# A change to a kernel

A Trainium2 kernel in raw Bass. Each change is traced through the code before it is run; then its result is given, and at the end why.

## The inputs

From the reference program:

~~~python
kernel_name = 'mk_xattn_ffn_d2_seqx_r8_13cc3f'
~~~

The reference program's inputs, by name, type and shape:

~~~text
x: float32 [16, 128, 256]
ctx_512: float32 [16, 128, 64]
L0_xattn_Wq: float32 [2048, 256]
L0_xattn_w_kc_q: float32 [16, 128, 192]
L0_xattn_w_kc_kv: float32 [16, 128, 64]
L0_xattn_W_qr: float32 [16, 192, 64]
L0_xattn_W_kr: float32 [16, 64, 64]
L0_xattn_Wo: float32 [256, 2048]
L0_ffn_gate_w: float32 [256, 8]
L0_ffn_fc1_w: float32 [8, 256, 256]
L0_ffn_fc1_b: float32 [8, 256]
L0_ffn_fc2_w: float32 [8, 256, 256]
L0_ffn_fc2_b: float32 [8, 256]
L0_ffn_alpha: float32 [8]
L1_xattn_Wq: float32 [256, 256]
L1_xattn_Wkv_expand: float32 [512, 64]
L1_xattn_Wout: float32 [256, 256]
L1_ffn_w_gate: float32 [704, 256]
L1_ffn_w_up: float32 [704, 256]
L1_ffn_w_down: float32 [256, 704]
L1_ffn_up_reorder_index: int32 [256]
L1_ffn_down_reorder_index: int32 [704]
~~~

## The kernel

This version passes the check below. Parts that the changes do not touch are left out, as marked.

~~~python
from contextlib import ExitStack
import numpy as np
import concourse.bass as bass
from concourse import mybir
ALU = mybir.AluOpType
ACT = mybir.ActivationFunctionType
AX = mybir.AxisListType
F32 = mybir.dt.float32
BF16 = mybir.dt.bfloat16
U32 = mybir.dt.uint32
F32R = mybir.dt.float32r
P = 128
NB = 16
D = 256
DC = D // P
DCTX = 64
H0, K0, DQ0, R0 = 16, 128, 192, 64
HALF = DQ0 // 2
NPAIR = H0 // 2
NE, TOPK = 8, 2
INTER = 256
IC = INTER // P
H1, HD1 = 16, 16
V1 = HD1 + 1
FF = 704
FCH = [(c * P, min(P, FF - c * P)) for c in range(-(-FF // P))]
# ... lines 27 to 32 stand in the diff
GB2 = 4
T2 = GB2 * P
NG2 = NB // GB2
SIGN_EXP = 0x7F800000
ROUND_FP8 = 1.5 * 2.0 ** 20
def build(nc, a, out):
    with ExitStack() as ctx:
        def sb(name, shape, dt=F32):
            return ctx.enter_context(nc.sbuf_tensor(name, shape, dt))
        def sem(name):
            return ctx.enter_context(nc.semaphore(name))
# ... lines 44 to 57 left out
        logits = sb("logits", [P, NB, NE])
        gatew = sb("gatew", [P, DC, NE])
        ropek_c = sb("ropek_c", [P, DCTX])
        ropek_s = sb("ropek_s", [P, DCTX])
# ... lines 62 to 68 stand in the diff
            wc_hi = sb1("wc_hi", [P, DC, H0, DQ0], F32R)
            wc_lo = sb1("wc_lo", [P, DC, H0, DQ0], F32R)
            wqk = sb1("wqk", [HALF, H0, 2, R0])
            wvo = sb1("wvo", [P, NPAIR, D])
            kvT = sb1("kvT", [P, NB * P])
            kvaug = sb1("kvaug", [P, NB, DCTX + 1])
            rope_c = sb1("rope_c", [HALF, 2, GB, P])
            rope_s = sb1("rope_s", [HALF, 2, GB, P])
        with ExitStack() as second:
            def sb2(name, shape):
                return second.enter_context(nc.sbuf_tensor(name, shape, F32R))
            fc1_hi, fc1_lo = sb2("fc1_hi", [P, NE, DC, INTER]), sb2("fc1_lo", [P, NE, DC, INTER])
# ... lines 81 to 83 left out
        wgu_lo = sb("wgu_lo", [P, DC, 2 * FF], F32R)
        wd_hi = sb("wd_hi", [P, NF, D], F32R)
        wd_lo = sb("wd_lo", [P, NF, D], F32R)
        wqm_hi = sb("wqm_hi", [P, DC, DC, 2, P], F32R)
# ... lines 88 to 95 stand in the diff
                v = region[0:parts, at:at + (n + 1) // 2].bitcast(BF16)
                v = v[:, 0:n]
            else:
                v = region[0:parts, at:at + n]
            names = "abcd"[:len(shape)]
            if len(shape) > 1:
                v = v.rearrange(f"p ({' '.join(names)}) -> p {' '.join(names)}",
                                **{k: s for k, s in zip(names[1:], shape[1:])})
            return v
        raw = arena
        r_wq = carve(raw, 0, P, [H0, D])
        r_wkcq = carve(raw, 4096, P, [H0, DQ0])
# ... lines 108 to 112 left out
        kvd = carve(raw, 16384, P, [NB, 2, DCTX])
# ... lines 114 to 123 left out
        xn2 = carve(raw, 15632, P, [GB, D])
        ctxhT = carve(raw, 16144, P, [NPAIR, GT])
# ... lines 126 to 158 stand in the diff
        sx_all = carve(late, 2560, P, [NB])
        st5 = carve(late, 2576, P, [6])
# ... lines 161 to 171 stand in the diff
        tm = carve(raw, 2816, P, [FF])
        qt = carve(raw, 3520, P, [2, FF], BF16)
        sxg = carve(raw, 4224, P, [4])
        st = carve(raw, 4228, P, [4, 2])
        ps = ctx.enter_context(nc.psum_tensor("ps", [P, 8, 512], F32))
        def bank(i):
# ... lines 178 to 184 stand in the diff
        dve_step = sem("dve_step")
        act_step = sem("act_step")
        pool_step = sem("pool_step")
        ln_stats, ln_rstd = sem("ln_stats"), sem("ln_rstd")
        kv_ready = sem("kv_ready")
# ... lines 190 to 199 stand in the diff
        s_mm, s_max, s_exp = sem("s_mm"), sem("s_max"), sem("s_exp")
        t_mm, t_out = sem("t_mm"), sem("t_out")
        o_mm, o_out = sem("o_mm"), sem("o_out")
        u_mm, u_out = sem("u_mm"), sem("u_out")
        y_mm, y_add = sem("y_mm"), sem("y_add")
        l_stats, l_rstd, l_xn, l_mm, l_out = (sem("l_stats"), sem("l_rstd"), sem("l_xn"), sem("l_mm"),
                                              sem("l_out"))
        g_mm, g_out = sem("g_mm"), sem("g_out")
        ld_2, ld_3, ld_i, ld_g = sem("ld_2"), sem("ld_3"), sem("ld_i"), sem("ld_g")
        ld_d = sem("ld_d")
        gate_exp, gate_max, comb_ready = sem("gate_exp"), sem("gate_max"), sem("comb_ready")
        h_mm, h_out, f_mm, f_acc, f_cp = sem("h_mm"), sem("h_out"), sem("f_mm"), sem("f_acc"), sem("f_cp")
        n_a, n_stats, n_eps, n_rstd, n_xn, n_mm, n_out = (sem("n_a"), sem("n_stats"), sem("n_eps"), sem("n_rstd"),
                                                          sem("n_xn"), sem("n_mm"), sem("n_out"))
        w3_ready, v3_mm, v3_out = sem("w3_ready"), sem("v3_mm"), sem("v3_out")
# ... lines 215 to 220 left out
        pad_set = sem("pad_set")
# ... lines 222 to 234 left out
        def wait(eng, s, v):
            if isinstance(v, int) and v <= 0:
                return
            eng.wait_ge(s, v)
# ... lines 239 to 275 left out
        QB, BB, SB, TB, OB, MB = (0, 1), 2, 3, 5, 6, 7
        FIRST = [("ctx", kvaug[:, :, 0:DCTX]), ("ropek_c", ropek_c[:]), ("ropek_s", ropek_s[:]), ("ident", ident[:])]
        WEIGHTS2 = [("L0_xattn_W_qr", r_wqrT), ("L0_xattn_W_kr", r_wkrT), ("L0_xattn_w_kc_kv", r_wkckv),
                    ("L0_xattn_Wo", r_woT)]
        CONSTS = [("rope_c", rope_c[:]), ("rope_s", rope_s[:]), ("L0_ffn_gate_w", gatew[:]),
                  ("identb", identb[:]), ("mask", mask[:])]
# ... lines 282 to 311 stand in the diff
        def uses(n, split):
# ... lines 313 to 327 left out
        def turned(u):
            if u < 4 * DC:
                j, hc, part = u // 4, u // 2 % DC, u % 2
                at, n = (0, 512) if part == 0 else (512, FF - 512)
                cols = slice(j * FF + at, j * FF + at + n)
# ... lines 333 to 338 left out
        LAST_ROWS = FCH[-1][1]
        last_turn = (wd_hi[0:LAST_ROWS, NF - 1], wd_lo[0:LAST_ROWS, NF - 1], bank(7)[0:LAST_ROWS, D:2 * D])
        @block.tensor
        def _(pe):
            mm = nc.tensor.matmul
# ... lines 344 to 347 left out
            pe.wait_ge(ld_ctx, 16 * len(FIRST))
            for n, (kind, m) in enumerate(PREP):
# ... lines 350 to 353 left out
                if kind == "x":
                    pe.wait_ge(xn_ready, GB * (m + 1))
                    for k in range(GB):
                        for c in range(DC):
                            last = nc.tensor.transpose(to[:, c, k * P:(k + 1) * P],
# ... lines 359 to 365 stand in the diff
                    pe.wait_ge(ld_w2, 16 * len(WEIGHTS2))
                    for k in range(4):
                        h = 8 * (m // 2) + m % 2 + 2 * k
                        r = slice(64 * (h % 2), 64 * (h % 2) + 64)
# ... lines 370 to 377 left out
                else:
                    pe.wait_ge(kv_ready, 2)
# ... lines 380 to 384 left out
            pe.wait_ge(ld_c, 16 * len(CONSTS))
# ... lines 386 to 502 left out
            def body(g, i):
# ... lines 504 to 509 left out
                transpose_c(g, i)
# ... lines 511 to 517 stand in the diff
                    return
                grp, e = s
                if e == 0:
                    wait(pe, h_out, grp)
                elif e == 1:
                    wait(pe, n_out, grp)
# ... lines 524 to 530 stand in the diff
                        last = nc.tensor.transpose(bank(0)[0:NE, b * P:(b + 1) * P], combg[:, b, :], ident[:])
                else:
                    for m in range(IC):
# ... lines 534 to 538 left out
            def down(g, i):
# ... lines 540 to 544 left out
                if e == BIAS_AT:
# ... lines 546 to 555 stand in the diff
                            h = (e % 2, m, slice(b * P, (b + 1) * P))
                            last = mm3(o, hT_hi[:, *h], hT_lo[:, *h], fc2_hi[:, e, m, :], fc2_lo[:, e, m, :],
                                       m == 0, m == IC - 1)
                last.then_inc(f_mm, 1)
            def next_x(g, i):
# ... lines 561 to 565 left out
                if not isinstance(g, int) or g < NG2:
                    pe.wait_ge(h_hi, IC * NE * (grp + 2))
                else:
                    pe.wait_ge(n_out, grp + 1)
                for c in range(DC):
                    for b in range(GB2):
# ... lines 572 to 592 stand in the diff
                    return
                grp, u = s[0], i % 8
                half = 2 * grp + i // 8
                wait(pe, pj_out, 3 * half + u)
# ... lines 597 to 606 left out
            def scores3(g, i):
# ... lines 608 to 611 left out
                f, half, b, w = STEPS3 * grp + k, 2 * grp + k // 8, k // 4 % 2, k % 4
                if k % 8 == 0:
                    pe.wait_ge(pj_out, 3 * half + 3)
# ... lines 615 to 650 left out
            def turn_weights(g, i):
# ... lines 652 to 655 left out
                if i < 4 * DC:
                    j, hc, part = i // 4, i // 2 % DC, i % 2
# ... lines 658 to 662 left out
                else:
                    for q in range(2):
                        at, n = FCH[2 * (i - 4 * DC) + q]
# ... lines 666 to 707 left out
            def gate_up(g, i):
# ... lines 709 to 715 left out
                for o in range(4):
# ... lines 717 to 719 left out
                    cols = slice(o * (FF // 2), (o + 1) * (FF // 2))
# ... lines 721 to 757 left out
        def _(act):
            def copy(o, i):
# ... lines 760 to 770 stand in the diff
            barrier(act, 1)
# ... lines 772 to 784 left out
            def probs_out(g, i):
# ... lines 786 to 792 left out
                copy(probT[:, p % 2].rearrange("p k t -> p (k t)"), bank(TB)).then_inc(t_out, 1)
            def ctx_out(g, i):
# ... lines 795 to 802 left out
                copy(ctxhT[:, p, :], bank(MB)[:, 0:GT]).then_inc(u_out, 1)
            def close_group(g, i):
# ... lines 805 to 808 left out
                if i == L_AT:
                    act.wait_ge(l_mm, grp + 1)
                    src = bank(MB).rearrange("p (c t) -> p c t", c=DC)
                    act.wait_ge(l_lo, grp + 1)
                    copy(xgT[:, :, :], src)
                    copy(xn_hi[:, :, bass.ds(grp * GT, GT)], src).then_inc(l_out, 1)
# ... lines 815 to 818 left out
            def q_out(g, i):
# ... lines 820 to 826 left out
                copy(qT[:, p % 2, :], bank(BB)[:, 0:GT]).then_inc(b_out, 1)
            def group_kv(g, i):
# ... lines 829 to 833 left out
                copy(kvTg, kvT[:, bass.ds(grp * GT, GT)]).then_inc(kv_copied, 1)
# ... lines 835 to 841 left out
            pipeline(act, NG, NPAIR, body)
# ... lines 843 to 852 stand in the diff
            def gelu(g, i):
                s = stage(g, i, 0, STEPS2, NG2)
# ... lines 855 to 859 left out
                if e == BIAS_AT:
                    wait(act, f_mm, n - NE)
                    copy(combT, bank(0)[0:NE, :]).then_inc(h_out, 1)
                    return
                wait(act, f_mm, n - 1 if e >= 2 else n - 2)
                for m in range(IC):
                    wait(act, h_lo, IC * (NE * grp + e - 1) + m + 1)
                    nc.scalar.activation(hT[:, m, :], bank(2 * (e % 2) + m), ACT.Gelu, bias=fc1b[:, e, m:m + 1])
# ... lines 868 to 874 stand in the diff
                    return
                grp = s[0]
                act.wait_ge(n_mm, grp + 1)
# ... lines 878 to 897 stand in the diff
                    return
                grp, u = s[0], i % 8
                half = 2 * grp + i // 8
                act.wait_ge(pj_mm, 3 * half + u + 1)
                wait(act, s3_mm, 8 * (half - 1))
                dst = k3[:, i // 8] if u == 2 else q3[:, i // 8, u]
                copy(dst.rearrange("p c t -> p (c t)"), bank(6)).then_inc(pj_out, 1)
# ... lines 905 to 916 left out
            def weights_hi(g, i):
# ... lines 918 to 920 left out
                hi, _, src = turned(i)
                if i == W_TURNS - 1:
                    copy(hi, src)
                    hi, _, src = last_turn
                copy(hi, src).then_inc(w4_hi, 1)
            def ctx_out3(g, i):
# ... lines 927 to 932 left out
                copy(ctx3T.rearrange("p c t -> p (c t)"), bank(7)[:, 0:D]).then_inc(u3_out, 1)
# ... lines 934 to 940 left out
            def x_turned(g, i):
# ... lines 942 to 948 left out
                copy(qxT[:, k % 2].rearrange("p c t -> p (c t)"), bank16(4)[:, 0:D]).then_inc(x5_out, 1)
            def silu(g, i):
# ... lines 951 to 959 left out
                nc.scalar.activation(tsl.rearrange("p (k n) -> p k n", k=2), ps[:, 0:2, 0:FF // 2], ACT.Silu,
                                     scale=sxg[:, k:k + 1]).then_inc(silu_out, 1)
            def scale_t(g, i):
# ... lines 963 to 969 left out
                nc.scalar.activation(tv[:, k % 2, :], tt, ACT.Copy, scale=st[:, k, 1:2]).then_inc(t_scaled, 1)
            def t_turned(g, i):
# ... lines 972 to 979 left out
                copy(qtT[0:LAST_ROWS, NF - 1, :],
                     bank16(5)[0:LAST_ROWS, (NF - 1) * P:NF * P]).then_inc(t5_out, 1)
# ... lines 982 to 988 left out
        def _(dve):
            V = nc.vector
            def step(ins):
# ... lines 992 to 1011 stand in the diff
                last = V.bn_aggr(mv[:, b, :], st6[:, b, :])
            step(last)
            V.tensor_scalar(veps[:], mv[:, :, 1], LN_EPS, None, ALU.add).then_inc(ln_stats, 1)
            dve.wait_ge(ln_rstd, 1)
            def normalise_half(first):
                for b in range(first, first + NB // 2):
                    V.tensor_scalar(xn_all[:, b % (NB // 2), :], x[:, b, :], mv[:, b, 0:1], rstd[:, b:b + 1],
                                    ALU.subtract, ALU.mult).then_inc(xn_ready, 1)
# ... lines 1020 to 1022 left out
            for n in range(len(PREP)):
                if is_split(n):
                    dve.wait_ge(prep_hi, uses(n, True))
                    src, hi, lo = prep_out(n)
                    V.tensor_tensor(lo, src, hi.bitcast(F32), ALU.subtract).then_inc(prep_lo, 1)
            barrier(dve, 1)
            dve.wait_ge(ld_c, 16 * len(CONSTS))
            rc = rope_c[:].rearrange("p a b t -> p (a b t)")
            rs = rope_s[:].rearrange("p a b t -> p (a b t)")
            def rope(g, i, h):
# ... lines 1033 to 1041 left out
                V.tensor_tensor(t2[:, h, :], q, rs, ALU.mult).then_inc(q_scaled, 1)
# ... lines 1043 to 1053 left out
            def normalise(g, i):
# ... lines 1055 to 1062 left out
                V.reciprocal(rsum[:, p % 2, :], o[:, :, DCTX]).then_inc(norm_r, 1)
# ... lines 1064 to 1069 left out
            def close_group(g, i):
# ... lines 1071 to 1076 left out
                V.tensor_tensor(xg, xg, bank(MB).rearrange("p (b d) -> p b d", b=GB), ALU.add).then_inc(y_add, 1)
# ... lines 1078 to 1093 left out
            def body(g, i):
                rope(g, i, 0)
                row_max(g, i)
                rope(g, i, 1)
                normalise(g, i)
# ... lines 1099 to 1105 stand in the diff
            dve.wait_ge(gate_exp, 1)
            every = [P, NB, NE, NE]
            mine = expl.unsqueeze(3).to_broadcast(every)
# ... lines 1109 to 1114 stand in the diff
            step(V.tensor_scalar(rank, rank, TOPK - 0.5, None, ALU.is_lt))
            step(V.tensor_tensor(rank, rank, expl, ALU.mult))
            step(V.tensor_reduce(lmax, rank, AX.X, ALU.add))
            step(V.reciprocal(lmax, lmax))
# ... lines 1119 to 1122 left out
            def group_comb(g, i):
# ... lines 1124 to 1129 left out
                V.tensor_copy(combg, comb[:, bass.ds(grp * GB2, GB2), :]).then_inc(f_cp, 1)
# ... lines 1131 to 1148 left out
            def layernorm2(g, i):
# ... lines 1150 to 1162 left out
                for b in range(GB2):
                    last = V.tensor_scalar(xn4[:, b, :], x[:, bass.ds(grp * GB2 + b, 1), :]
# ... lines 1165 to 1170 stand in the diff
                    return
# ... lines 1172 to 1174 left out
                tok = bass.ds(s[0] * T2, T2)
                dve.wait_ge(n_hi, s[0] + 1)
# ... lines 1177 to 1185 stand in the diff
                rows, width = w.shape[1], w.shape[2]
                m = wm[:, 0:rows * width].rearrange("p (k d) -> p k d", k=rows)
                if part == 0:
                    step(V.tensor_reduce(ws[:, k], w, AX.X, ALU.max, apply_absolute_value=True))
# ... lines 1190 to 1196 left out
                else:
                    step(V.tensor_tensor(w, w, m, ALU.subtract))
                    last = V.tensor_tensor(w, w, ws[:, k].unsqueeze(2).to_broadcast([P, rows, width]), ALU.mult)
                    if q == 5:
                        last.then_inc(w4_quant, 1)
# ... lines 1202 to 1233 stand in the diff
                    return
# ... lines 1235 to 1240 left out
            def probs_out3(g, i):
# ... lines 1242 to 1248 left out
                V.tensor_copy(probT3[:, k % 2].rearrange("p o t -> p (o t)"), bank(4)).then_inc(t3_out, 1)
            def normalise3(g, i):
# ... lines 1251 to 1257 left out
                V.reciprocal(rsum3, o[:, :, HD1]).then_inc(o3_r, 1)
                dve.wait_ge(o3_r, b + 1)
                V.tensor_tensor(ctx3.rearrange("p (h d) -> p h d", h=H1), o[:, :, 0:HD1],
                                rsum3.unsqueeze(2).to_broadcast([P, H1, HD1]), ALU.mult).then_inc(o3_out, 1)
            def add3(g, i):
# ... lines 1263 to 1268 left out
                V.tensor_tensor(xb, xb, bank(7)[:, D:2 * D], ALU.add).then_inc(y3_add, 1)
            def weights_lo(g, i):
# ... lines 1271 to 1273 left out
                hi, lo, src = turned(i)
                if i == W_TURNS - 1:
                    V.tensor_tensor(lo, src, hi.bitcast(F32), ALU.subtract)
                    hi, lo, src = last_turn
                V.tensor_tensor(lo, src, hi.bitcast(F32), ALU.subtract).then_inc(w4_lo, 1)
# ... lines 1279 to 1319 left out
            def product(g, i, piece):
# ... lines 1321 to 1324 left out
                if piece == 0:
# ... lines 1326 to 1328 left out
                    V.scalar_tensor_tensor(tt.rearrange("p (k n) -> p k n", k=2), ps[:, 2:4, 0:FF // 2],
                                           sxg[:, k:k + 1], tsl.rearrange("p (k n) -> p k n", k=2),
                                           ALU.mult, ALU.mult).then_inc(t_prod, 1)
# ... lines 1332 to 1334 left out
                if piece == 2:
                    dve.wait_ge(t_max, f + 1)
                    V.tensor_scalar(st[:, k, 0:1], st[:, k, 0:1], 1.0 / FP8_MAX, None, ALU.mult).then_inc(t_scale, 1)
                    dve.wait_ge(t_scale, f + 1)
                    V.reciprocal(st[:, k, 1:2], st[:, k, 0:1]).then_inc(t_recip, 1)
            def quantise_t(g, i, piece):
# ... lines 1341 to 1350 left out
                if piece == 1:
                    dve.wait_ge(t_expo, f + 1)
                    V.tensor_scalar(tm, tm, 2.0 ** -6, ROUND_FP8, ALU.max, ALU.mult).then_inc(t_magic, 1)
                if piece == 2:
                    dve.wait_ge(t_magic, f + 1)
                    V.tensor_tensor(v, v, tm, ALU.add).then_inc(t_sum, 1)
                if piece == 3:
                    dve.wait_ge(t_sum, f + 1)
                    wait(dve, t5_mm, f - 1)
                    V.tensor_tensor(qt[:, k % 2, :], v, tm, ALU.subtract).then_inc(t5_q, 1)
# ... lines 1361 to 1369 left out
            def group_scales(g, i):
# ... lines 1371 to 1374 left out
                V.tensor_copy(sxg, sx_all[:, bass.ds(STEPS4 * s[0], STEPS4)]).then_inc(sxg_ready, 1)
# ... lines 1376 to 1386 left out
            pipeline(dve, NG4, STEPS4, body4)
# ... lines 1388 to 1393 stand in the diff
            def add_rope(g, i, h):
# ... lines 1395 to 1406 left out
            def rsqrt_var(g, i):
# ... lines 1408 to 1412 left out
                G.tensor_tensor(veps[:, 0:GB], mv[:, 0:GB, 1], epst[:, 0:GB], ALU.add).then_inc(pool_step, 1)
                pool.wait_ge(pool_step, grp + 1)
                G.tensor_tensor(rstd[:, 0:GB], veps[:, 0:GB], mhalf[:, 0:GB], ALU.pow).then_inc(l_rstd, 1)
            def x_lo(g, i):
# ... lines 1417 to 1419 left out
                if s is None:
                    G.memset(unread_pool[:], 0.0).then_inc(l_lo, 1)
# ... lines 1422 to 1424 left out
                G.tensor_tensor(xn_lo[:, :, tok], xgT, xn_hi[:, :, tok].bitcast(F32), ALU.subtract).then_inc(l_lo, 1)
# ... lines 1426 to 1432 left out
            def rsqrt2(g, i):
# ... lines 1434 to 1437 left out
                wait(pool, n_stats, grp + 1)
# ... lines 1439 to 1457 stand in the diff
                if s is None or i >= NE:
# ... lines 1459 to 1462 left out
                for m in range(IC):
                    pool.wait_ge(h_hi, IC * (NE * grp + e) + m + 1)
                    G.tensor_tensor(hT_lo[:, e % 2, m, :], hT[:, m, :], hT_hi[:, e % 2, m, :].bitcast(F32),
                                    ALU.subtract).then_inc(h_lo, 1)
                if isinstance(g, int):
# ... lines 1468 to 1475 stand in the diff
                s = stage(g, i, Y3, STEPS3, NG3)
# ... lines 1477 to 1480 left out
                G.tensor_tensor(ve5[:, 0:1], mv5[:, 1:2], epst[:, 0:1], ALU.add).then_inc(x5_eps, 1)
                pool.wait_ge(x5_eps, b + 1)
                G.tensor_tensor(ve5[:, 1:2], ve5[:, 0:1], mhalf[:, 0:1], ALU.pow).then_inc(x5_rstd, 1)
# ... lines 1484 to 1489 left out
    return np.repeat(np.sin(f), 2, axis=-1), np.repeat(np.cos(f), 2, axis=-1)
def kernel(**inputs):
# ... lines 1492 to 1496 left out
    def chunks(m):
        return c(m.reshape(-1, P, m.shape[-1]).transpose(1, 0, 2))
    arr = {"x": c(w["x"].transpose(1, 0, 2)), "ctx": c(w["ctx_512"].transpose(1, 0, 2)),
# ... lines 1500 to 1507 left out
    arr["L0_ffn_gate_w"] = chunks(w["L0_ffn_gate_w"])
    arr["L0_ffn_fc1_w"] = c(w["L0_ffn_fc1_w"].reshape(NE, DC, P, INTER).transpose(2, 0, 1, 3))
    arr["L0_ffn_fc2_w"] = c(w["L0_ffn_fc2_w"].reshape(NE, IC, P, D).transpose(2, 0, 1, 3))
# ... lines 1511 to 1517 stand in the diff
    arr["L1_ffn_w_down"] = chunks(w["L1_ffn_w_down"])
    di = w["L1_ffn_down_reorder_index"]
    whole = FF // P * P
# ... lines 1521 to 1542 left out
~~~

## The check

Each version is built for the chip and then run in the instruction-level simulator with its race detector on. The run must end, and the outputs must be finite and agree with the reference within bounds. A version can fail by a data race, a semaphore race, a deadlock, NaN or inf, wrong values, a read of memory that it has not written, or a refusal by the build. The simulator fills memory that was never written with NaN and refuses most reads of bytes that still belong to an earlier tile.

## Change 1, to the kernel above

~~~diff
--- before.py
+++ after.py
@@ -27,6 +27,7 @@
 FP8_MAX = 448.0
 LN_EPS = 1e-5
 MASKED = -3.0e38
+QUERY_SCALE = float(HD1) ** -0.5
 GB = 2
 GT = GB * P
 NG = NB // GB
@@ -62,7 +63,7 @@
         NF = len(FCH)
         idx_a = sb("idx_a", [P, NF - 1], mybir.dt.int32)
         idx_b = sb("idx_b", [FCH[-1][1], 1], mybir.dt.int32)
-        arena = sb("arena", [P, 18976])
+        arena = sb("arena", [P, 19232])
         with ExitStack() as first:
             def sb1(name, shape, dt=F32):
                 return first.enter_context(nc.sbuf_tensor(name, shape, dt))
@@ -88,8 +89,7 @@
         wqm_lo = sb("wqm_lo", [P, DC, DC, 2, P], F32R)
         qxT = sb("qxT", [P, 2, DC, P], F32R)
         qtT = sb("qtT", [P, NF, P], F32R)
-        ctxT = sb("ctxT", [DCTX, NB * P])
-        late = sb("late", [P, 2600])
+        late = sb("late", [P, 4648])
         def carve(region, at, parts, shape, dt=F32):
             n = int(np.prod(shape))
             if dt == BF16:
@@ -126,33 +126,33 @@
         xgT = carve(raw, 18192, P, [DC, GT])
         fc1 = carve(raw, 0, P, [NE, DC, INTER])
         fc2 = carve(raw, 4096, P, [NE, IC, D])
-        hT = carve(raw, 8192, P, [IC, T2])
-        xn4 = carve(raw, 9216, P, [GB2, D])
-        combT = carve(raw, 10240, NE, [T2])
-        combg = carve(raw, 10752, P, [GB2, NE])
-        expl = carve(raw, 10784, P, [NB, NE])
-        above = carve(raw, 10912, P, [NB, NE, NE])
-        tied = carve(raw, 11936, P, [NB, NE, NE])
-        rank = carve(raw, 12960, P, [NB, NE])
-        lmax = carve(raw, 13088, P, [NB])
-        comb = carve(raw, 13104, P, [NB, NE])
-        before = carve(raw, 13232, P, [NE, NE])
-        alpha = carve(raw, 13296, P, [NE])
-        fc1b = carve(raw, 13304, P, [NE, IC])
-        fc2b = carve(raw, 13320, NE, [D])
-        wq1 = carve(raw, 0, P, [DC, D])
-        wqm = carve(raw, 512, P, [DC, DC, 2, P])
-        wkv1 = carve(raw, 1536, DCTX, [2 * D])
-        wout1 = carve(raw, 2048, P, [DC, D])
-        vaug = carve(raw, 2560, P, [NB, H1, V1])
-        q3 = carve(raw, 6912, P, [2, 2, DC, GT])
-        k3 = carve(raw, 8960, P, [2, DC, GT])
-        prob3 = carve(raw, 9984, P, [4, 4, P])
-        probT3 = carve(raw, 12032, P, [2, 4, P])
-        ctx3 = carve(raw, 13056, P, [D])
-        ctx3T = carve(raw, 13312, P, [DC, P])
-        nmax3 = carve(raw, 13568, P, [4, 4])
-        rsum3 = carve(raw, 13584, P, [H1])
+        hT = carve(raw, 8448, P, [IC, T2])
+        xn4 = carve(raw, 9472, P, [GB2, D])
+        combT = carve(raw, 10496, NE, [T2])
+        combg = carve(raw, 11008, P, [GB2, NE])
+        expl = carve(raw, 11040, P, [NB, NE])
+        above = carve(raw, 11168, P, [NB, NE, NE])
+        tied = carve(raw, 12192, P, [NB, NE, NE])
+        rank = carve(raw, 13216, P, [NB, NE])
+        lmax = carve(raw, 13344, P, [NB])
+        comb = carve(raw, 13360, P, [NB, NE])
+        before = carve(raw, 13488, P, [NE, NE])
+        alpha = carve(raw, 13552, P, [NE])
+        fc1b = carve(raw, 13560, P, [NE, IC])
+        fc2b = carve(raw, 13576, NE, [D])
+        wkv1 = carve(raw, 0, DCTX, [2 * D])
+        wout1 = carve(raw, 512, P, [DC, D])
+        wqm = carve(raw, 1024, P, [DC, DC, 2, P])
+        ctxT = carve(raw, 2048, DCTX, [NB * P])
+        vaug = carve(raw, 4096, P, [NB, H1, V1])
+        q3 = carve(raw, 8448, P, [2, 2, DC, GT])
+        k3 = carve(raw, 10496, P, [2, DC, GT])
+        probT3 = carve(raw, 11520, P, [2, 4, P])
+        ctx3 = carve(raw, 12544, P, [D])
+        ctx3T = carve(raw, 12800, P, [DC, P])
+        nmax3 = carve(raw, 13056, P, [4, 4])
+        rsum3 = carve(raw, 13072, P, [H1])
+        prob3 = carve(late, 2600, P, [4, 4, P])
         qx_all = carve(late, 0, P, [NB, D], BF16)
         xn5 = carve(late, 2048, P, [D])
         m5 = carve(late, 2304, P, [D])
@@ -161,11 +161,11 @@
         mv5 = carve(late, 2582, P, [2])
         ve5 = carve(late, 2584, P, [2])
         s5 = carve(late, 2586, P, [2])
-        wgu_n = carve(raw, 13700, P, [2 * NF, D])
-        wd_n = carve(raw, 16772, P, [DC, FF])
-        wm = carve(raw, 18180, P, [3 * D])
-        ws = carve(raw, 18948, P, [2 * NF + DC])
-        wr = carve(raw, 18962, P, [2 * NF + DC])
+        wgu_n = carve(raw, 13956, P, [2 * NF, D])
+        wd_n = carve(raw, 17028, P, [DC, FF])
+        wm = carve(raw, 18436, P, [3 * D])
+        ws = carve(raw, 19204, P, [2 * NF + DC])
+        wr = carve(raw, 19218, P, [2 * NF + DC])
         tsl = carve(raw, 0, P, [FF])
         tt = carve(raw, 704, P, [FF])
         tv = carve(raw, 1408, P, [2, FF])
@@ -178,7 +178,7 @@
             return ps[:, i, :]
         def bank16(i):
             return ps[:, i, :].bitcast(BF16)
-        ld_x, ld_w, ld_c, ld_f = sem("ld_x"), sem("ld_w"), sem("ld_c"), sem("ld_f")
+        ld_x, ld_w, ld_wb, ld_c = sem("ld_x"), sem("ld_w"), sem("ld_wb"), sem("ld_c")
         ld_f1 = sem("ld_f1")
         phase_end = sem("phase_end")
         stored = sem("stored")
@@ -190,10 +190,10 @@
         xn_ready = sem("xn_ready")
         norm_r, ln_a = sem("norm_r"), sem("ln_a")
         prep_mm, prep_hi, prep_lo, prep_whole = sem("prep_mm"), sem("prep_hi"), sem("prep_lo"), sem("prep_whole")
+        kv_step, ones_set = sem("kv_step"), sem("ones_set")
         ld_ctx, ld_w2, l_lo = sem("ld_ctx"), sem("ld_w2"), sem("l_lo")
-        h_hi = sem("h_hi")
-        fc_hi, fc_lo, h_lo, n_hi, wqm_set, wqm_split = (sem("fc_hi"), sem("fc_lo"), sem("h_lo"), sem("n_hi"),
-                                                        sem("wqm_set"), sem("wqm_split"))
+        h_hi, fc_hi1, fc_lo1 = sem("h_hi"), sem("fc_hi1"), sem("fc_lo1")
+        fc_hi, fc_lo, h_lo, n_hi, wqm_split = (sem("fc_hi"), sem("fc_lo"), sem("h_lo"), sem("n_hi"), sem("wqm_split"))
         q_mm, q_scaled, q_roped = sem("q_mm"), sem("q_scaled"), sem("q_roped")
         b_mm, b_out = sem("b_mm"), sem("b_out")
         kv_copied = sem("kv_copied")
@@ -282,30 +282,40 @@
         block = ctx.enter_context(nc.Block())
         @block.sync
         def _(sp):
-            sp.dma_start(x[:], a["x"]).then_inc(ld_x, 16)
-            sp.dma_start(r_wq, a["L0_xattn_Wq"]).then_inc(ld_w, 16)
-            sp.dma_start(r_wkcq, a["L0_xattn_w_kc_q"]).then_inc(ld_w, 16)
+            for half in range(2):
+                b = slice(half * NB // 2, (half + 1) * NB // 2)
+                sp.dma_start(x[:, b, :], a["x"][:, b, :]).then_inc(ld_x, 16)
+            for half, ld in enumerate((ld_w, ld_wb)):
+                h = slice(half * H0 // 2, (half + 1) * H0 // 2)
+                sp.dma_start(r_wq[:, h, :], a["L0_xattn_Wq"][:, h, :]).then_inc(ld, 16)
+                sp.dma_start(r_wkcq[:, h, :], a["L0_xattn_w_kc_q"][:, h, :]).then_inc(ld, 16)
+            for name, dst in WEIGHTS2:
+                sp.dma_start(dst, a[name]).then_inc(ld_w2, 16)
+            for name, dst in CONSTS:
+                sp.dma_start(dst, a[name]).then_inc(ld_c, 16)
             sp.dma_start(idx_a[:], a["idx_a"]).then_inc(ld_i, 16)
             sp.dma_start(idx_b[:], a["idx_b"]).then_inc(ld_i, 16)
             barrier(sp, 1)
             sp.dma_start(fc1, a["L0_ffn_fc1_w"]).then_inc(ld_f1, 16)
             sp.dma_start(fc2, a["L0_ffn_fc2_w"]).then_inc(ld_f1, 16)
             barrier(sp, 2)
-            sp.dma_start(wd_n, a["L1_ffn_w_down"]).then_inc(ld_d, 16)
             for name, dst in (("before", before), ("L0_ffn_alpha", alpha), ("L0_ffn_fc1_b", fc1b),
                               ("L0_ffn_fc2_b", fc2b)):
                 sp.dma_start(dst, a[name]).then_inc(ld_2, 16)
+            sp.dma_start(wd_n, a["L1_ffn_w_down"]).then_inc(ld_d, 16)
+            sp.wait_ge(fc_lo, NE)
+            sp.wait_ge(fc_lo1, NE)
+            for name, dst in (("L1_xattn_Wq", wqm), ("L1_xattn_Wkv", wkv1), ("L1_xattn_Wout", wout1),
+                              ("ctxT", ctxT)):
+                sp.dma_start(dst, a[name]).then_inc(ld_3, 16)
             barrier(sp, 3)
-            for name, dst in (("L1_xattn_Wq", wq1), ("L1_xattn_Wkv", wkv1), ("L1_xattn_Wout", wout1), ("ctxT", ctxT[:])):
-                sp.dma_start(dst, a[name]).then_inc(ld_3, 16)
             barrier(sp, 4)
             with sp.Fori(0, NG4) as g:
                 sp.wait_ge(x5_done, (g + 1) * STEPS4)
                 sp.dma_start(out[:, bass.ds(g * STEPS4, STEPS4), :],
                              x[:, bass.ds(g * STEPS4, STEPS4), :]).then_inc(stored, 16)
             sp.wait_ge(stored, 16 * NG4)
-        PREP = ([("x", g) for g in range(NB // 4)] + [("wc", h) for h in range(H0)]
-                + [("x", g) for g in range(NB // 4, NB // 2)] + [("qk", n) for n in range(H0 // 4)]
+        PREP = ([("x", g) for g in range(NB // 2)] + [("wc", h) for h in range(H0)] + [("qk", n) for n in range(H0 // 4)]
                 + [("vo", n) for n in range(NPAIR // 2)] + [("kv", n) for n in range(NB // 4)])
         def is_split(n):
             return PREP[n][0] in ("x", "wc")
@@ -359,7 +369,7 @@
                                                        xn_all[:, (GB * m + k) % (NB // 2), c * P:(c + 1) * P],
                                                        ident[:])
                 elif kind == "wc":
-                    pe.wait_ge(ld_w, 32)
+                    pe.wait_ge(ld_w if m < H0 // 2 else ld_wb, 32)
                     for c in range(DC):
                         last = mm(to[:, c, :], r_wq[:, m, c * P:(c + 1) * P], r_wkcq[:, m, :])
                 elif kind == "qk":
@@ -511,7 +521,6 @@
                 to_rank(g, i)
             pipeline(pe, NG, NPAIR, body)
             barrier(pe, 2)
-            pe.wait_ge(ld_2, 64)
             def up(g, i):
                 s = stage(g, i, 0, STEPS2, NG2)
                 if s is None or i > BIAS_AT:
@@ -524,7 +533,7 @@
                 else:
                     pe.wait_ge(h_hi, IC * (NE * grp + e - 1))
                 if isinstance(g, int) and e < NE:
-                    pe.wait_ge(fc_lo, e + 1)
+                    pe.wait_ge(fc_lo1, e + 1)
                 if e == BIAS_AT:
                     pe.wait_ge(f_cp, grp + 1)
                     for b in range(GB2):
@@ -546,10 +555,14 @@
                     pe.wait_ge(h_out, grp + 1)
                 else:
                     pe.wait_ge(h_lo, IC * (NE * grp + e + 1))
+                    if isinstance(g, int) and g == 0:
+                        pe.wait_ge(fc_lo, e + 1)
                 wait(pe, f_acc, n - (0 if e == 0 else 1))
                 for b in range(GB2):
                     o = bank(4 + 2 * (e % 2) + b // 2)[:, (b % 2) * D:(b % 2 + 1) * D]
                     if e == BIAS_AT:
+                        if b == 0:
+                            pe.wait_ge(ld_2, 64)
                         last = mm(o, combT[:, b * P:(b + 1) * P], fc2b)
                     else:
                         for m in range(IC):
@@ -572,21 +585,25 @@
                         last = nc.tensor.transpose(bank(2 + c)[:, b * P:(b + 1) * P],
                                                    xn4[:, b, c * P:(c + 1) * P], ident[:])
                 last.then_inc(n_mm, 1)
+            def values(g, i):
+                if not isinstance(g, int) or g != NG2 or i != 0:
+                    return
+                pe.wait_ge(ld_3, 64)
+                pe.wait_ge(h_out, NG2)
+                for n in range(NB // 2):
+                    wait(pe, v3_out, n - 1)
+                    for b in range(2):
+                        last = mm(bank(n % 2)[:, b * D:(b + 1) * D], ctxT[:, (2 * n + b) * P:(2 * n + b + 1) * P],
+                                  wkv1[:, D:2 * D])
+                    last.then_inc(v3_mm, 1)
             def body2(g, i):
                 up(g, i)
                 next_x(g, i)
                 down(g, i)
+                values(g, i)
             pipeline(pe, NG2, STEPS2, body2)
             barrier(pe, 3)
-            pe.wait_ge(ld_3, 64)
-            for n in range(NB // 2):
-                wait(pe, v3_out, n - 7)
-                for b in range(2):
-                    last = mm(bank(n % 8)[:, b * D:(b + 1) * D], ctxT[:, (2 * n + b) * P:(2 * n + b + 1) * P],
-                              wkv1[:, D:2 * D])
-                last.then_inc(v3_mm, 1)
             pe.wait_ge(wqm_split, 2)
-            pe.wait_ge(v3_out, NB // 2)
             def project(g, i):
                 s = stage(g, i, 0, STEPS3, NG3)
                 if s is None or i % 8 > 2:
@@ -760,11 +777,11 @@
                 return nc.scalar.activation(o, i, ACT.Copy)
             for name, dst in FIRST:
                 act.dma_start(dst, a[name]).then_inc(ld_ctx, 16)
-            for name, dst in WEIGHTS2:
-                act.dma_start(dst, a[name]).then_inc(ld_w2, 16)
-            for name, dst in CONSTS:
-                act.dma_start(dst, a[name]).then_inc(ld_c, 16)
             for n in range(len(PREP)):
+                if n == NB // 2 + H0:
+                    act.wait_ge(kv_step, 3)
+                    for twice in range(2):
+                        copy(kvd[:, :, twice, :], kvaug[:, :, 0:DCTX]).then_inc(kv_ready, 1)
                 act.wait_ge(prep_mm, n + 1)
                 src, dst, _ = prep_out(n)
                 copy(dst, src).then_inc(prep_hi if is_split(n) else prep_whole, 1)
@@ -843,10 +860,11 @@
             barrier(act, 2)
             def split_expert(e):
                 if e < NE:
-                    copy(fc1_hi[:, e], fc1[:, e])
+                    copy(fc1_hi[:, e], fc1[:, e]).then_inc(fc_hi1, 1)
                     copy(fc2_hi[:, e], fc2[:, e]).then_inc(fc_hi, 1)
             act.wait_ge(ld_f1, 32)
             split_expert(0)
+            split_expert(1)
             act.wait_ge(gate_max, 1)
             nc.scalar.activation(expl, expl, ACT.Exp).then_inc(gate_exp, 1)
             act.wait_ge(ld_2, 64)
@@ -868,7 +886,7 @@
                     nc.scalar.activation(hT_hi[:, e % 2, m, :], bank(2 * (e % 2) + m), ACT.Gelu,
                                                 bias=fc1b[:, e, m:m + 1]).then_inc(h_hi, 1)
                 if isinstance(g, int):
-                    split_expert(e + 1)
+                    split_expert(e + 2)
             def next_x(g, i):
                 s = stage(g, 0, 1, STEPS2, NG2)
                 if s is None or i != LN_AT:
@@ -878,20 +896,24 @@
                 for c in range(DC):
                     last = copy(xn_hi[:, c, bass.ds(grp * T2, T2)], bank(2 + c))
                 last.then_inc(n_hi, 1)
+            def values(g, i):
+                if not isinstance(g, int) or g != NG2 or i != 0:
+                    return
+                act.wait_ge(w3_ready, 1)
+                for n in range(NB // 2):
+                    act.wait_ge(v3_mm, n + 1)
+                    for b in range(2):
+                        last = copy(vaug[:, 2 * n + b, :, 0:HD1],
+                                    bank(n % 2)[:, b * D:(b + 1) * D].rearrange("p (h d) -> p h d", h=H1))
+                    last.then_inc(v3_out, 1)
             def body2(g, i):
                 gelu(g, i)
                 next_x(g, i)
+                values(g, i)
             pipeline(act, NG2, STEPS2, body2)
             barrier(act, 3)
-            act.wait_ge(w3_ready, 1)
-            act.wait_ge(wqm_set, 1)
-            copy(wqm_hi[:], wqm).then_inc(wqm_split, 1)
-            for n in range(NB // 2):
-                act.wait_ge(v3_mm, n + 1)
-                for b in range(2):
-                    last = copy(vaug[:, 2 * n + b, :, 0:HD1],
-                                bank(n % 8)[:, b * D:(b + 1) * D].rearrange("p (h d) -> p h d", h=H1))
-                last.then_inc(v3_out, 1)
+            act.wait_ge(ld_3, 64)
+            nc.scalar.activation(wqm_hi[:], wqm, ACT.Copy, scale=QUERY_SCALE).then_inc(wqm_split, 1)
             def project(g, i):
                 s = stage(g, i, 0, STEPS3, NG3)
                 if s is None or i % 8 > 2:
@@ -992,20 +1014,10 @@
                 then_next(dve, ins, dve_step, "dve")
             V.memset(mhalf[:], -0.5)
             V.memset(epst[:], LN_EPS)
-            V.memset(kvaug[:, :, DCTX:DCTX + 1], 1.0)
-            dve.wait_ge(ld_ctx, 16 * len(FIRST))
-            hc = DCTX // 2
-            kv, tmp = kvaug[:, :, 0:DCTX], kvd[:, :, 1, :]
-            V.tensor_tensor(tmp[:, :, 0:hc], kv[:, :, hc:DCTX],
-                            ropek_s[:, 0:hc].unsqueeze(1).to_broadcast([P, NB, hc]), ALU.mult)
-            step(V.tensor_tensor(tmp[:, :, hc:DCTX], kv[:, :, 0:hc],
-                                 ropek_s[:, hc:DCTX].unsqueeze(1).to_broadcast([P, NB, hc]), ALU.mult))
-            step(V.tensor_tensor(kv, kv, ropek_c[:].unsqueeze(1).to_broadcast([P, NB, DCTX]), ALU.mult))
-            step(V.tensor_tensor(kv, kv, tmp, ALU.add))
-            V.tensor_copy(kvd[:, :, 0, :], kv).then_inc(kv_ready, 1)
-            V.tensor_copy(kvd[:, :, 1, :], kv).then_inc(kv_ready, 1)
-            dve.wait_ge(ld_x, 16)
+            V.memset(kvaug[:, :, DCTX:DCTX + 1], 1.0).then_inc(ones_set, 1)
             for b in range(NB):
+                if b % (NB // 2) == 0:
+                    dve.wait_ge(ld_x, 16 if b == 0 else 32)
                 V.bn_stats(st6[:, b, :], x[:, b, :])
             step(V.memset(veps[:], 0.0))
             for b in range(NB):
@@ -1099,7 +1111,15 @@
                 close_group(g, i)
             pipeline(dve, NG, NPAIR, body)
             barrier(dve, 2)
-            dve.wait_ge(ld_2, 64)
+            def expert_lo(e):
+                if e < NE:
+                    dve.wait_ge(fc_hi1, e + 1)
+                    V.tensor_tensor(fc1_lo[:, e], fc1[:, e], fc1_hi[:, e].bitcast(F32), ALU.subtract)\
+                        .then_inc(fc_lo1, 1)
+            for j in range(2):
+                last = V.memset(wgu_n[LAST_ROWS:P, NF * j + NF - 1, :], 1.0)
+            last.then_inc(pad_set, 1)
+            expert_lo(0)
             step(V.tensor_reduce(lmax, logits[:], AX.X, ALU.max))
             V.tensor_tensor(expl, logits[:], lmax.unsqueeze(2).to_broadcast([P, NB, NE]),
                             ALU.subtract).then_inc(gate_max, 1)
@@ -1109,6 +1129,8 @@
             other = expl.unsqueeze(2).to_broadcast(every)
             V.tensor_tensor(above, other, mine, ALU.is_gt)
             step(V.tensor_tensor(tied, other, mine, ALU.is_equal))
+            expert_lo(1)
+            dve.wait_ge(ld_2, 64)
             step(V.tensor_tensor(tied, tied, before.unsqueeze(1).to_broadcast(every), ALU.mult))
             step(V.tensor_tensor(above, above, tied, ALU.add))
             step(V.tensor_reduce(rank, above, AX.X, ALU.add))
@@ -1165,6 +1187,10 @@
                                            .rearrange("p a d -> p (a d)"), mv[:, b, 0:1], rstd[:, b:b + 1],
                                            ALU.subtract, ALU.mult)
                 last.then_inc(n_xn, 1)
+            def ones_of_values(g, i):
+                if isinstance(g, int) and g == NG2 and i == 0:
+                    dve.wait_ge(fc_lo, NE)
+                    V.memset(vaug[:, :, :, HD1:V1], 1.0).then_inc(w3_ready, 1)
             def next_x_lo(g, i):
                 s = stage(g, 0, 1, STEPS2, NG2)
                 if i != LN_AT:
@@ -1177,9 +1203,6 @@
                 for c in range(DC):
                     last = V.tensor_tensor(xn_lo[:, c, tok], bank(2 + c), xn_hi[:, c, tok].bitcast(F32), ALU.subtract)
                 last.then_inc(n_out, 1)
-            for j in range(2):
-                last = V.memset(wgu_n[LAST_ROWS:P, NF * j + NF - 1, :], 1.0)
-            last.then_inc(pad_set, 1)
             def quantise_weights(q, part):
                 k, w = (slice(3 * q, 3 * q + 3), wgu_n[:, 3 * q:3 * q + 3, :]) if q < 4 else \
                     (slice(2 * NF + q - 4, 2 * NF + q - 3), wd_n[:, q - 4:q - 3, :])
@@ -1202,32 +1225,26 @@
             def weights(g, i):
                 if not isinstance(g, int) or g > 0 or i == 0:
                     return
-                if i == 1:
-                    dve.wait_ge(ld_g, 16 * 2 * NF)
-                    dve.wait_ge(ld_d, 16)
-                    dve.wait_ge(pad_set, 1)
                 for n in (2 * (i - 1), 2 * i - 1):
+                    if n % 3 == 0 and n < 12:
+                        dve.wait_ge(ld_g, 16 * (n + 3))
+                    if n == 12:
+                        dve.wait_ge(ld_d, 16)
                     quantise_weights(n // 3, n % 3)
             def body2(g, i):
+                if isinstance(g, int) and g == 0:
+                    expert_lo(i + 2)
                 group_comb(g, i)
                 layernorm2(g, i)
+                ones_of_values(g, i)
                 accumulate(g, i)
                 next_x_lo(g, i)
                 weights(g, i)
             pipeline(dve, NG2, STEPS2, body2)
             barrier(dve, 3)
-            V.memset(vaug, 1.0).then_inc(w3_ready, 1)
-            step(V.memset(wqm, 0.0))
-            dve.wait_ge(ld_3, 64)
-            for c in range(DC):
-                for ct in range(DC):
-                    for e in range(2):
-                        pick = wqm[:, c, ct, e, :].rearrange("p (w e d) -> p w e d", w=4, e=2)[:, :, e, :]
-                        src = wq1[:, c, ct * P:(ct + 1) * P].rearrange("p (w e d) -> p w e d", w=4, e=2)[:, :, e, :]
-                        last = V.tensor_scalar(pick, src, float(HD1) ** -0.5, None, ALU.mult)
-            last.then_inc(wqm_set, 1)
             dve.wait_ge(wqm_split, 1)
-            V.tensor_tensor(wqm_lo[:], wqm, wqm_hi[:].bitcast(F32), ALU.subtract).then_inc(wqm_split, 1)
+            V.scalar_tensor_tensor(wqm_lo[:], wqm, QUERY_SCALE, wqm_hi[:].bitcast(F32), ALU.mult, ALU.subtract)\
+                .then_inc(wqm_split, 1)
             def row_max3(g, i):
                 s = stage(g, i, S3, STEPS3, NG3)
                 if s is None:
@@ -1388,6 +1405,19 @@
         @block.gpsimd
         def _(pool):
             G = nc.gpsimd
+            pool.wait_ge(ld_ctx, 16 * len(FIRST))
+            pool.wait_ge(ones_set, 1)
+            hc = DCTX // 2
+            kv, tmp = kvaug[:, :, 0:DCTX], kvd[:, :, 1, :]
+            G.tensor_tensor(tmp[:, :, 0:hc], kv[:, :, hc:DCTX],
+                            ropek_s[:, 0:hc].unsqueeze(1).to_broadcast([P, NB, hc]), ALU.mult)
+            G.tensor_tensor(tmp[:, :, hc:DCTX], kv[:, :, 0:hc],
+                            ropek_s[:, hc:DCTX].unsqueeze(1).to_broadcast([P, NB, hc]), ALU.mult)\
+                .then_inc(kv_step, 1)
+            pool.wait_ge(kv_step, 1)
+            G.tensor_tensor(kv, kv, ropek_c[:].unsqueeze(1).to_broadcast([P, NB, DCTX]), ALU.mult).then_inc(kv_step, 1)
+            pool.wait_ge(kv_step, 2)
+            G.tensor_tensor(kv, kv, tmp, ALU.add).then_inc(kv_step, 1)
             pool.wait_ge(ln_stats, 1)
             G.tensor_tensor(rstd[:], veps[:], mhalf[:], ALU.pow).then_inc(ln_rstd, 1)
             barrier(pool, 1)
@@ -1439,19 +1469,27 @@
                 G.tensor_tensor(veps[:, 0:GB2], mv[:, 0:GB2, 1], epst[:, 0:GB2], ALU.add).then_inc(n_eps, 1)
                 pool.wait_ge(n_eps, grp + 1)
                 G.tensor_tensor(rstd[:, 0:GB2], veps[:, 0:GB2], mhalf[:, 0:GB2], ALU.pow).then_inc(n_rstd, 1)
-            pool.wait_ge(ld_i, 32)
-            for j, name in enumerate(("L1_ffn_w_gate", "L1_ffn_w_up")):
-                for k, (at, n) in enumerate(FCH):
-                    ix = idx_a[:, k:k + 1] if k < NF - 1 else idx_b[:]
-                    if k == NF - 1:
-                        pool.wait_ge(pad_set, 1)
-                    G.indirect_dma_start(
-                        out=wgu_n[0:n, NF * j + k, :], out_offset=None, in_=a[name],
-                        in_offset=bass.IndirectOffsetOnAxis(ap=ix.bitcast(U32), axis=0)).then_inc(ld_g, 16)
+            def gather(n):
+                j, k = n // NF, n % NF
+                ix = idx_a[:, k:k + 1] if k < NF - 1 else idx_b[:]
+                if k == NF - 1:
+                    pool.wait_ge(pad_set, 1)
+                G.indirect_dma_start(
+                    out=wgu_n[0:FCH[k][1], n, :], out_offset=None,
+                    in_=a[("L1_ffn_w_gate", "L1_ffn_w_up")[j]],
+                    in_offset=bass.IndirectOffsetOnAxis(ap=ix.bitcast(U32), axis=0)).then_inc(ld_g, 16)
+            def gathers(g, i):
+                if not isinstance(g, int) or g > 0 or i > 3:
+                    return
+                if i == 0:
+                    gather(6)
+                    gather(7)
+                    gather(8)
+                else:
+                    gather(8 + i)
             def expert_lo(e):
                 if e < NE:
                     pool.wait_ge(fc_hi, e + 1)
-                    G.tensor_tensor(fc1_lo[:, e], fc1[:, e], fc1_hi[:, e].bitcast(F32), ALU.subtract)
                     G.tensor_tensor(fc2_lo[:, e], fc2[:, e], fc2_hi[:, e].bitcast(F32), ALU.subtract).then_inc(fc_lo, 1)
             def activations_lo(g, i):
                 s = stage(g, i, 0, STEPS2, NG2)
@@ -1468,8 +1506,12 @@
                     expert_lo(e + 1)
             def body2(g, i):
                 activations_lo(g, i)
+                gathers(g, i)
                 rsqrt2(g, i)
+            pool.wait_ge(ld_i, 32)
             expert_lo(0)
+            for n in range(6):
+                gather(n)
             pipeline(pool, NG2, STEPS2, body2)
             barrier(pool, 3)
             def rsqrt_x(g, i):
@@ -1511,7 +1553,11 @@
     arr["L0_ffn_fc1_b"] = c(w["L0_ffn_fc1_b"].reshape(NE, IC, P).transpose(2, 0, 1))
     arr["L0_ffn_fc2_b"] = c(w["L0_ffn_fc2_b"])
     arr["L0_ffn_alpha"] = c(np.broadcast_to(w["L0_ffn_alpha"], (P, NE)))
-    arr["L1_xattn_Wq"] = chunks(w["L1_xattn_Wq"].T)
+    by_parity = np.zeros((P, DC, DC, 2, P // (2 * HD1), 2, HD1), np.float32)
+    cols = chunks(w["L1_xattn_Wq"].T).reshape(P, DC, DC, P // (2 * HD1), 2, HD1)
+    for e in range(2):
+        by_parity[:, :, :, e, :, e] = cols[:, :, :, :, e]
+    arr["L1_xattn_Wq"] = by_parity.reshape(P, DC, DC, 2, P)
     arr["L1_xattn_Wkv"] = c(w["L1_xattn_Wkv_expand"].T)
     arr["L1_xattn_Wout"] = chunks(w["L1_xattn_Wout"].T)
     arr["L1_ffn_w_gate"], arr["L1_ffn_w_up"] = c(w["L1_ffn_w_gate"]), c(w["L1_ffn_w_up"])
~~~

### Trace

1. Hunks in order.
 - Constants: adds `QUERY_SCALE`. `arena` 18976→19232, `late` 2600→4648; `ctxT` leaves its own tensor for `raw` 2048.
 - Carves: phase-2 and phase-3 buffers shift; `wq1` goes; `prob3` goes to `late`; `wgu_n`, `wd_n`, `wm`, `ws`, `wr` move up 256.
 - Semaphores: `ld_wb`, `kv_step`, `ones_set`, `fc_hi1`, `fc_lo1` added; `ld_f`, `wqm_set` removed.
 - SP: `x` in two DMAs on `ld_x`; weight halves on `ld_w`/`ld_wb`; WEIGHTS2 and CONSTS from SP; phase-3 loads before barrier 3.
 - PREP: all eight "x" first.
 - PE: waits on `ld_wb`, `fc_lo1`, `fc_lo`; `ld_2` wait moved into `down`; `values` on banks 0 and 1.
 - ACT: `kvd` copies, `split_expert` two ahead, `values`, scaled `wqm_hi`.
 - DVE: rope of kv removed, stats by halves of `x`, `expert_lo` for fc1, `ones_of_values`, staged `ld_g` waits, fused `wqm_lo`.
 - Pool: kv rope, spread gathers, fc2 only in `expert_lo`.
 - Host: Wq laid out by parity.

2. Carves. Phase 2: `hT` 8448+1024=9472, `xn4` to 10496, `combT` 11008, `combg` 11040, `expl` 11168, `above` 12192, `tied` 13216, `rank` 13344, `lmax` 13360, `comb` 13488, `before` 13552, `alpha` 13560, `fc1b` 13576, `fc2b` 13832. `wgu_n` 13956+3072=17028, `wd_n` 18436, `wm` 19204, `ws` 19218, `wr` 19232, exactly the arena. Phase 3: `ctxT` 2048 to 4096, `vaug` 4096+4352=8448, `q3` 10496, `k3` 11520, `probT3` 12544, `ctx3` 12800, `ctx3T` 13056, `rsum3` ends 13088. `prob3` 2600+2048=4648. No overlap within a phase. Net growth per partition is 1024+8192−8192 = 1 KiB; the total cannot be formed.

3. Can the early phase-3 loads overwrite `fc1` while it is read? SP does `sp.wait_ge(fc_lo, NE)` and `sp.wait_ge(fc_lo1, NE)`. `fc_lo1` follows DVE's read of `fc1[:, e]` and, through `fc_hi1`, ACT's. The loads write raw 0 to 4096, which is only `fc1`. Closed. `vaug` covers `fc2` and 8192–8448; the DVE memset waits `fc_lo, NE`, whose Pool reads waited on `fc_hi`. `hT` begins at 8448. Closed by that wait.

4. Does `values` collide with banks 0 and 1? Their last use is expert 6 by `gelu` and the `combT` transpose into bank 0. `pe.wait_ge(h_out, NG2)` follows ACT's copy of the last `combT`, which is after ACT's gelu reads. `next_x` uses banks 2 and 3, `down` 4 to 7. For n=2, `wait(pe, v3_out, 1)` protects bank 0; n=7 waits 6. ACT reads after `v3_mm` n+1, and writes `vaug` after `w3_ready`. Closed.

5. Does the expert pipeline deadlock? ACT splits experts 0 and 1 before waiting `gate_max`; DVE's `expert_lo(0)` needs only `fc_hi1` 1. DVE `expert_lo(1)` needs 2. At group 0, i=0, `expert_lo(2)` needs `fc_hi1` 3, given after gelu(0), which needs up(0) and `fc_lo1` 1. At i=4, `expert_lo(6)` needs gelu(4), which needs `f_mm` 3, that is down(2), which needs `f_acc` 1. That comes from an earlier DVE trip if `accumulate` lags by up to three steps; its body is left out. No printed cycle appears. At i≥6 `e < NE` stops it.

6. The kv rope moved to Pool. `kvaug` data wait `ld_ctx`, full count 64. The two temporaries precede `kv_step` 1. Is the first one, which has no increment, complete by then? Each Q7 core takes the Pool instructions in order on its own partitions, and the increment joins all eight; the operands are partition-aligned. ACT waits `kv_step` 3 before n=24, the first "qk", then gives `kv_ready` twice. PE's "kv" entries come later. Closed by `pe.wait_ge(kv_ready, 2)`.

7. New operands. Pool's `tensor_tensor` operands are all SBUF. `V.scalar_tensor_tensor(wqm_lo[:], wqm, QUERY_SCALE, ...)` takes two SBUF tensors starting at partition 0, and ACT's scale is an immediate. `wqm` is completely written by the host array `[P, DC, DC, 2, P]`, zeros included; ACT waits `ld_3` 64 and DVE waits on `wqm_split`. Closed.

8. Waits on weights: `ld_w` and `ld_wb` each receive two DMAs and are awaited at 32, the total. `ld_w2`, `ld_c`, `ld_2`, `ld_3`, `ld_f1` are also awaited at totals. Closed.

9. `x` halves. SP issues `sp.dma_start(x[:, b, :], ...).then_inc(ld_x, 16)` for blocks 0–7 and again for 8–15, with no wait between. DVE does `dve.wait_ge(ld_x, 16 if b == 0 else 32)`. Can 16 be reached by anything but the first DMA? The Trainium skill's DMA page states that each participating engine adds its own +1, that two DMAs in flight on one semaphore can fill a count from the later one, and that one semaphore per in-flight slot is needed. With 128 partitions k is 16: fifteen increments of the first and one of the second make 16, while one engine's partitions of blocks 0–7 are still missing. `bn_stats(st6[:, 0, :], x[:, 0, :])` then starts. Nothing else orders it. The same SP queue does not help, since that page denies FIFO completion. The wait can be met by different increments.

10. Gathers: before the pipeline Pool issues `gather(0)` to `gather(5)`, six on `ld_g`, without waits between. DVE at i=1, n=0 waits `16 * 3 = 48`, while these six transfers alone can post up to 96. Gather 3, 4 or 5 may supply part of the 48, while rows of `wgu_n` 0–2 are missing. At n=3 the wait is 96, and gathers 6 to 8 may already be issued by Pool's i=0. At n=6 it is 144, with 9 to 11 following. Only n=9, at 192, is the total. The old wait, `16 * 2 * NF`, was the total. This repeats step 9's fault.

11. Do the other shared semaphores pose the same question? `fc_hi1`, `fc_lo1` and `kv_step` are each incremented by one compute engine, so their counts rise in one order. `pad_set` is awaited before gathers 5 and 11. Closed.

12. The layout, banks and expert handshake close on the printed lines. The fault met first is the partial wait on `ld_x` at 16 of 32, at the very start on DVE; the `ld_g` waits repeat it. It is a property of the issue structure on every schedule, though actual stale data is only possible. A detector that checks which increments can meet a wait is expected to report a semaphore race. The remaining doubt is whether the simulator treats DMAs of one queue as ordered.

Verdict before the run: it fails with a semaphore race (chance of passing: 24 in 100).

### Result

The version failed with a semaphore race.

~~~text
SemaphoreRace: DVE (I-5056) waits for semaphore $100 ld_x >= 16, which can be met by SP (I-52) (incremented it to 16) and also by SP (I-53) (incremented it to 32): on hardware the wait may pass after either.
~~~

## Trying a fix

Step 9 found this fault: I-52 and I-53 are the two `x` loads on `ld_x`, and DVE's I-5056 waits for 16 of their 32. Step 10's partial `ld_g` waits repeat it. Each awaited portion needs its own semaphore, awaited at its total.

~~~diff
--- before.py
+++ after.py
@@ -180,5 +180,5 @@
             return ps[:, i, :].bitcast(BF16)
         ld_x, ld_w, ld_wb, ld_c = sem("ld_x"), sem("ld_w"), sem("ld_wb"), sem("ld_c")
-        ld_f1 = sem("ld_f1")
+        ld_f1, ld_xb = sem("ld_f1"), sem("ld_xb")
         phase_end = sem("phase_end")
         stored = sem("stored")
@@ -206,5 +206,6 @@
                                               sem("l_out"))
         g_mm, g_out = sem("g_mm"), sem("g_out")
-        ld_2, ld_3, ld_i, ld_g = sem("ld_2"), sem("ld_3"), sem("ld_i"), sem("ld_g")
+        ld_2, ld_3, ld_i = sem("ld_2"), sem("ld_3"), sem("ld_i")
+        ld_g = [sem(f"ld_g{q}") for q in range(4)]
         ld_d = sem("ld_d")
         gate_exp, gate_max, comb_ready = sem("gate_exp"), sem("gate_max"), sem("comb_ready")
@@ -283,7 +284,7 @@
         @block.sync
         def _(sp):
-            for half in range(2):
+            for half, ld in enumerate((ld_x, ld_xb)):
                 b = slice(half * NB // 2, (half + 1) * NB // 2)
-                sp.dma_start(x[:, b, :], a["x"][:, b, :]).then_inc(ld_x, 16)
+                sp.dma_start(x[:, b, :], a["x"][:, b, :]).then_inc(ld, 16)
             for half, ld in enumerate((ld_w, ld_wb)):
                 h = slice(half * H0 // 2, (half + 1) * H0 // 2)
@@ -1018,5 +1019,5 @@
             for b in range(NB):
                 if b % (NB // 2) == 0:
-                    dve.wait_ge(ld_x, 16 if b == 0 else 32)
+                    dve.wait_ge(ld_x if b == 0 else ld_xb, 16)
                 V.bn_stats(st6[:, b, :], x[:, b, :])
             step(V.memset(veps[:], 0.0))
@@ -1228,5 +1229,5 @@
                 for n in (2 * (i - 1), 2 * i - 1):
                     if n % 3 == 0 and n < 12:
-                        dve.wait_ge(ld_g, 16 * (n + 3))
+                        dve.wait_ge(ld_g[n // 3], 48)
                     if n == 12:
                         dve.wait_ge(ld_d, 16)
@@ -1478,5 +1479,5 @@
                     out=wgu_n[0:FCH[k][1], n, :], out_offset=None,
                     in_=a[("L1_ffn_w_gate", "L1_ffn_w_up")[j]],
-                    in_offset=bass.IndirectOffsetOnAxis(ap=ix.bitcast(U32), axis=0)).then_inc(ld_g, 16)
+                    in_offset=bass.IndirectOffsetOnAxis(ap=ix.bitcast(U32), axis=0)).then_inc(ld_g[n // 3], 16)
             def gathers(g, i):
                 if not isinstance(g, int) or g > 0 or i > 3:
~~~

Each half of `x` now meets a wait for its semaphore's only 16. Each `ld_g` entry receives three gathers and is awaited at 48, its total, before the matching three rows of `wgu_n` are quantised. Four semaphores are added, and their full number cannot be counted from the printed lines. A left-out use of `ld_x` or `ld_g`, or a fault elsewhere in the large change that the first message hid, remains the main risk. Chance of passing: 77 in 100.

The patched version passed the check.

The run confirms that the wait at 16 on `ld_x` was the fault and that the split semaphores satisfy the check; it was not run on a chip. The patch cures the fault: both loads of `x` and all gathers stay in flight as before, and only four more semaphores are spent. No run tested the `ld_g` hunk alone, so its need rests on the same rule, not on a message.

## Why change 1 failed

The message says that either load of `x` can meet the wait. The rule behind it is in the Trainium skill's DMA page: up to 16 engines each post their own +1 and finish independently, and one queue does not order the completion of its DMAs. A count below the total in flight names no DMA.

Before the change, one DMA loaded `x` and one wait took its full 16; the gathers were awaited at their total.

A chip could be harmed: `bn_stats` may read rows of blocks 0–7 that have not landed. The DMA page reports stale partitions from such sharing on trn2; for this kernel it is not run.

The trace in hindsight. The forecast before the first run was right, and step 9 decided it. Step 10 says that the six gathers go out "without waits between", but `gather(5)` has k = 5 = NF − 1 and first does `pool.wait_ge(pad_set, 1)`; what is absent is a wait on another gather's completion. Its finding stands: 48, 96 and 144 are partial counts of 192, and the patched version lacks them. The result settles step 12's doubt: the checker does not take the increments of these two DMAs of one SP queue as ordered. Step 5 rested on left-out lines of `accumulate`; the passing run shows no deadlock there.

To carry over. When several DMAs share a semaphore, whether a load was split or a wait was lowered below their total, check every wait below the total of the increments that can be in flight. Give each separately awaited piece, or group awaited at its full count, its own semaphore, or wait for the full total, or order the issue of the later piece after the wait.
